# A change to a kernel

A Trainium2 kernel in raw Bass. Each change is traced through the code before it is run; then its result is given, and at the end why.

## The inputs

From the reference program:

~~~python
kernel_name = 'mk_hybrid_d1_jaxref_r8_b96e72'
~~~

The reference program's inputs, by name, type and shape:

~~~text
L0_attn_a_input_data: float32 [16, 256, 128]
L0_attn_a_qk: float32 [128, 128]
L0_attn_a_ov: float32 [128, 128]
L0_attn_b_ln1_g: float32 [128]
L0_attn_b_ln1_b: float32 [128]
L0_attn_b_w_in: float32 [128, 512]
L0_attn_b_w_conv: float32 [256, 4]
L0_attn_b_b_conv: float32 [256]
L0_attn_b_w_xproj: float32 [256, 96]
L0_attn_b_w_dt: float32 [64, 256]
L0_attn_b_b_dt: float32 [256]
L0_attn_b_A_log: float32 [256, 16]
L0_attn_b_Dp: float32 [256]
L0_attn_b_w_out: float32 [256, 128]
L0_attn_b_ln2_g: float32 [128]
L0_attn_b_ln2_b: float32 [128]
L0_attn_b_w_ff1: float32 [128, 512]
L0_attn_b_b_ff1: float32 [512]
L0_attn_b_w_ff2: float32 [512, 128]
L0_attn_b_b_ff2: float32 [128]
L0_ffn_Wg: float32 [128, 8]
L0_ffn_W1: float32 [8, 128, 256]
L0_ffn_W2: float32 [8, 256, 128]
~~~

## The kernel

This version passes the check below. Parts that the changes do not touch are left out, as marked.

~~~python
from contextlib import ExitStack
import concourse.bass as bass
from concourse import mybir
P = 128
ALU = mybir.AluOpType
ACT = mybir.ActivationFunctionType
AX = mybir.AxisListType.X
F32 = mybir.dt.float32
BF16 = mybir.dt.bfloat16
F16 = mybir.dt.float16
I32 = mybir.dt.int32
EPS = 1e-5
# ... lines 13 to 15 left out
class Chain:
    def __init__(self, eng, sem):
        self.eng, self.sem = eng, sem
# ... lines 19 to 29 left out
    def wait(self):
        at = self.base + self.k
        self.eng.wait_ge(self.sem, at if self.i is None else self.i * self.per + at)
# ... lines 33 to 35 left out
def hybrid_kernel(nc, x_in, qk, ov, ln1_g, ln1_b, w_in, w_conv, b_conv, w_xproj, w_dt, b_dt, A_log, Dp, w_out,
                  ln2_g, ln2_b, w_ff1, b_ff1, w_ff2, b_ff2, Wg, W1, W2, out, normed_rows, routed_out):
    B, S, D = x_in.shape
    T = B * S
# ... lines 40 to 44 left out
    RT = NT + E - 1
    TURNS = -(-NT // 3)
    DI, TAPS = w_conv.shape
    NB = DI // P
    N = A_log.shape[1]
# ... lines 50 to 52 left out
    G = 512
    NG = T // G
    GT = G // P
    GB = G // S
    PAD = TAPS - 1
    SP_ = S + PAD
    PR = R + 2 * N
# ... lines 60 to 62 left out
    assert NT * E == 256 and RT % 6 == 3 and NT % 6 == 2 and FF == 2 * DI and TAPS == GT and S == 2 * P
    with ExitStack() as ctx:
        def sb(name, shape, dt=F32):
            return ctx.enter_context(nc.sbuf_tensor(name, shape, dt))
        def sem(name):
            return ctx.enter_context(nc.semaphore(name))
        y_ps = ctx.enter_context(nc.psum_tensor("y_ps", [P, 2, 512], F32))
        bank = [y_ps[:, k, :] for k in range(2)]
        bank += [ctx.enter_context(nc.psum_tensor(f"bank{k}", [P, 512], F32)) for k in range(2, 4)]
        decay_ps = ctx.enter_context(nc.psum_tensor("decay_ps", [P, 2, NB, G], F32))
        bank += [decay_ps[:, s, b, :] for s in range(2) for b in range(NB)]
        bank = [b[:, :] for b in bank]
        X = sb("X", [P, NT, D])
        regions = sb("regions", [P, 4, NB, T])
        r_delta, r_du, r_xm, r_zs = (regions[:, k] for k in range(4))
        delta, du, xm, zs = r_delta, r_du, r_xm, r_zs
        W1s = r_du[:, 0, 0:E * F].rearrange("p (e f) -> p e f", e=E)
        W2s = r_du[:, 0, E * F:2 * E * F].rearrange("p (e c d) -> p e c d", e=E, c=FC)
        conv_sum = r_du[:, 0, 0:2 * G].rearrange("p (s t) -> p s t", s=2)
# ... lines 82 to 89 left out
        couples = flat[:, 2 * NB * T - (E - 1) * 2 * D:2 * NB * T + RT * 2 * D].rearrange("p (k w) -> p k w", w=2 * D)
# ... lines 91 to 102 left out
        wconv_row = early[0:1, 512:512 + TAPS * DI].rearrange("p (k c) -> p k c", k=TAPS)
# ... lines 104 to 106 left out
        def carve(at, *shape):
# ... lines 108 to 111 left out
            v = work[:, at:at + n]
# ... lines 113 to 122 left out
        xsT_t = [carve(4352, G), carve(5504, G)]
        xs = carve(0, 2, GT, P)
        xsT = carve(1024, 2, G)
# ... lines 126 to 153 left out
        proj = carve(0, 2, G)
        pos_part = [carve(4096, NB, G), carve(2048, NB, G)]
        ln_part = [carve(5120, NB, G), carve(3072, NB, G)]
        xaT = carve(2048, B, SP_)
        h = carve(0, 4, NB, G)
        decay = carve(4096, 2, NB, G)
        hT = carve(2048, FFC, G)
        xs_d = carve(4096, GT, P)
        xsT_d = carve(4608, G)
        ident = sb("ident", [P, P])
# ... lines 164 to 173 left out
        diagB = [r_du[:, b, 0:4 * P].rearrange("p (s t) -> p s t", t=P) for b in range(NB)]
        no_rows = r_du[:, 1, 0:N * P // 2]
# ... lines 176 to 207 left out
        win_s = sb("win_s", [P, 2 * DI])
        wfold = sb("wfold", [P, TAPS, DI])
        dBuT1 = sb("dBuT1", [P, GT, DI])
        dBuT = [wfold, dBuT1]
        duT = sb("duT", [P, 2, DI])
        C_bc2 = sb("C_bc2", [P, 2, G])
        C_bc = [C_bc2[:, 0], C_bc2[:, 1], win_s[:, :]]
        B_T = sb("B_T", [P, NT, N])
# ... lines 216 to 219 left out
        bconv_s = sb("bconv_s", [P, NB])
        wconv_s = sb("wconv_s", [P, NB, TAPS])
        wx_s = sb("wx_s", [P, NB, R + 2 * N])
        wdt_s = sb("wdt_s", [R, DI])
        bdt_s = sb("bdt_s", [P, NB])
        Aneg = sb("Aneg", [P, NB, N])
        Dp_s = sb("Dp_s", [P, NB])
        diagD = sb("diagD", [P, NB, P])
        wout_s = sb("wout_s", [P, NB, D])
# ... lines 229 to 231 left out
        yT = [wff[:, :, :].rearrange("p a (k d) -> p (a k) d", d=DI)] * (NG - 1) + [dBuT1[:, :, :]]
# ... lines 233 to 243 left out
        s_weights = sem("s_weights")
# ... lines 245 to 312 left out
        m_z_ps = sem("m_z_ps")
        m_z = sem("m_z")
        m_dt_ps = sem("m_dt_ps")
        m_dt = sem("m_dt")
        m_bt_ps = sem("m_bt_ps")
        m_bt = sem("m_bt")
        s_c_rows = [sem(f"s_c_rows{s}") for s in range(2)]
        m_raw_ps = sem("m_raw_ps")
        m_raw = sem("m_raw")
        m_abs = sem("m_abs")
        m_relu = sem("m_relu")
# ... lines 324 to 329 stand in the diff
        c_scaled = sem("c_scaled")
        s_diag = sem("s_diag")
        c_dBu = sem("c_dBu")
        c_decay = sem("c_decay")
        c_h = sem("c_h")
        s_C = [sem(f"s_C{k}") for k in range(3)]
        c_hC = sem("c_hC")
        c_y = sem("c_y")
        c_yT = sem("c_yT")
        c_yd = sem("c_yd")
        c_gated = sem("c_gated")
        p_out_ps = sem("p_out_ps")
        p_sum = sem("p_sum")
# ... lines 343 to 355 left out
        diag_rows = nc.dram_tensor("diag_rows", (2, P * (N * P + 1)), F32, kind="Internal").ap()
        diag_line = [diag_rows[b:b + 1, 0:P * N * P].rearrange("a (t w) -> (a t) w", w=N * P) for b in range(2)]
        diag_at = [diag_rows[b:b + 1, :].rearrange("a (t w) -> (a t) w", w=N * P + 1)[:, 0:N * P].rearrange(
            "t (n q) -> t n q", q=P)[:, :, 0] for b in range(2)]
        def col(v, axis=1):
            return v.unsqueeze(axis)
        def over_tiles(v):
            return col(v, 2).broadcast_to([P, E, NT])
        def over_experts(v):
            return col(v, 1).broadcast_to([P, E, NT])
        def by_tile(v):
            return v.rearrange("p e j -> p j e")
        c_rows = routed_out[0:N * T // D, :].rearrange("(n a) d -> n (a d)", n=N)
        STEPS = NG * N
        def tokens_of(g):
            return slice(g * G, (g + 1) * G)
        def rows(routed, i):
            return routed[bass.ds(i * (3 * P), 3 * P), :].rearrange("(k p) d -> p k d", p=P)
        def slot(i, kind):
            return i % 2 * 2 * GT + kind * GT
        def apart(eng, semaphore, value):
            eng.wait_ge(semaphore, value)
            eng.sem_inc(s_passed, 1)
        block = ctx.enter_context(nc.Block())
        N_WEIGHTS = 16
        X1_BANK = (3, 1)
        UNFOLDED = NG - 3
        X0_BANK = {NG - 3: 6, NG - 2: 2, NG - 1: 7}
        SUM_LAG = 3
# ... lines 385 to 391 stand in the diff
        TURN_BANK = 4
        LAST_Y_BANK = (7, 5)
        GATE_BANK = 3
        TOKEN_BANK = (0, 2)
        LOGIT_BANK = 4
        HIDDEN_BANK = (2, 6, 7, 1)
        BEHIND = 3
        Y_LAG = 2
        Y_TURNS = (4, 6)
        GATES = (4, 6)
        FIRST = 1
# ... lines 403 to 408 left out
        COUNT_BANK = (3, 1)
# ... lines 410 to 412 left out
        def _(sp):
# ... lines 414 to 418 left out
            sp.dma_start(wg_rows, Wg.rearrange("(a d) e -> a (d e)", a=1).broadcast_to([P, D * E])).then_inc(
# ... lines 420 to 426 left out
            def ld(dst, src):
                sp.dma_start(dst, src).then_inc(s_weights, 16)
            with nc.allow_non_contiguous_dma(reason="small weights"):
# ... lines 430 to 441 left out
                ld(Dp_s[:, :], Dp.rearrange("(b p) -> p b", p=P))
# ... lines 443 to 445 left out
            for b in range(2):
                sp.dma_start(diag_line[b].rearrange("t (h w) -> t h w", h=2),
                             col(no_rows).broadcast_to([P, 2, N * P // 2])).then_inc(s_diag_rows, 16)
# ... lines 449 to 451 left out
            def diagonals(four):
                g, k = four // FOURS, four % FOURS
                if four > 1:
                    sp.wait_ge(c_dBu, 4 * (four - 1))
                if k == 0 and g > 1:
                    sp.wait_ge(s_diag_rows, 16 * (4 + len(SCATTER_TURNS) * (g - 1)))
# ... lines 458 to 473 left out
            for g in range(NG):
                sp.wait_ge(m_dt, g + 1)
                sp.dma_start(c_rows[:, tokens_of(g)], proj[R + N:PR, g % 2]).then_inc(s_c_rows[g % 2], 16)
                if g == 4:
                    sp.wait_ge(s_diag_rows, 32)
                    sp.wait_ge(m_bt, 2)
                    for ahead in range(2):
                        scattered_b(ahead, slice(0, N))
            sp.wait_ge(s_diag_rows, 64)
            sp.wait_ge(c_uT_ps, 2)
            diagonals(0)
            for s in range(2):
                sp.wait_ge(s_c_rows[s], 16 * NG // 2)
            for m in range(STEPS):
# ... lines 488 to 499 stand in the diff
                    sp.dma_start(wff2_s, w_ff2.rearrange("(c p) d -> p c d", p=P)).then_inc(s_ff, 16)
                    sp.dma_start(bff2_s, b_ff2.rearrange("(a d) -> a d", a=1).broadcast_to([P, D])).then_inc(s_ff, 16)
            sp.wait_ge(c_uT_ps, NG * 2)
            sp.wait_ge(c_dBu, STEPS)
            experts(1)
            for g in range(NG):
                a, b = g * GT, (g + 1) * GT
                sp.wait_ge(d_x, g + 1)
                sp.dma_start(both_tiles[:, a:b, D:2 * D], X[:, a:b, :]).then_inc(s_rows, 16)
            sp.wait_ge(ffn[1].turn.xs, 1)
            sp.dma_start(both_tiles[:, :, 0:D], XN).then_inc(kept, 16)
            sp.wait_ge(s_out, 16 * NT)
        @block.gpsimd
        def _(pool):
# ... lines 514 to 520 left out
            ch.step(pool.memset(ident[:, :], 0.0))
            ch.link(pool.memset(mask[:, :], 0.0))
            ch.step(pool.affine_select(out=ident[:, :], in_=ident[:, :], compare_op=ALU.not_equal, fill=1.0, base=0,
# ... lines 524 to 568 left out
            def routed(f):
                pool.wait_ge(f.source, f.n)
                pool.wait_ge(f.kept, 16 * f.n)
                for i in range(TURNS):
                    if i > 1:
                        pool.wait_ge(f.x_ps, i - 1)
                    for s in range(min(3, NT - i * 3)):
                        k = i * 3 + s
                        pool.indirect_dma_start(out=xin[:, i % 2, s, :], out_offset=None, in_=normed_rows,
                                                in_offset=bass.IndirectOffsetOnAxis(ap=source[:, k:k + 1],
                                                                                    axis=0)).then_inc(f.loaded[i % 2], 16)
                pool.wait_ge(f.stored, 16 * (RT // 3 + 1))
                for j in range(NT):
                    pool.indirect_dma_start(out=Y[:, j, :], out_offset=None, in_=routed_out,
                                            in_offset=bass.IndirectOffsetOnAxis(ap=pos[:, j:j + 1],
# ... lines 584 to 598 stand in the diff
                pool.tensor_tensor(h[:, m % 4], h[:, m % 4], col(C_bc[m % 3]).broadcast_to([P, NB, G]),
                                   ALU.mult).then_inc(c_hC, 1)
            pool.wait_ge(s_ff, 48)
            for g in range(NG):
                pool.wait_ge(p_xa, g + 1)
                pool.tensor_tensor(X[:, g * GT:(g + 1) * GT, :], X[:, g * GT:(g + 1) * GT, :],
                                   col(bff2_s, 1).broadcast_to([P, GT, D]), ALU.add).then_inc(p_biased, 1)
                if g == 0:
                    slot_tables()
            f = ffn[1]
            pool.wait_ge(s_rows, 16 * NG)
            pool.wait_ge(f.source, 2)
# ... lines 611 to 623 left out
        def _(act):
            ch = Chain(act, a_chain)
            A = nc.scalar.activation
            act.preload_act_table(ACT.Exp)
            def attend(n, c=0):
# ... lines 629 to 631 left out
                if has(-1):
                    act.wait_ge(a_pT_ps, n + c)
                    A(pT_a[:, 1 - s], bank[1][:, 0:384], ACT.Copy).then_inc(a_pT, 1)
                if has(0):
                    act.wait_ge(a_max, (n * 2) + (2 * c + 2))
                    A(pr_a[:, s, 0:P], sc_a[:, s, 0:P], ACT.Exp, scale=-1.0, bias=nmax[:, s, 0:1],
                      accum_out=psum_e[:, s, 0:1])
                    A(pr_a[:, s, P:P + S], sc_a[:, s, P:P + S], ACT.Exp, scale=-1.0, bias=nmax[:, s, 1:2],
                      accum_out=psum_e[:, s, 1:2]).then_inc(a_exp, 1)
                if has(1):
                    act.wait_ge(a_uv_ps, n + (c + 2))
                    A(uv_a[:, 1 - s, 0:S], bank[3 - s][:, 0:S], ACT.Copy).then_inc(a_uv, 1)
                    if has(-1):
                        act.wait_ge(a_out_ps, n + c)
                    A(uv_a[:, 1 - s, S:2 * S], bank[3 - s][:, S:2 * S], ACT.Copy)
# ... lines 647 to 651 left out
            def tokens_turned(g):
                act.wait_ge(ffn[0].turn.ps, g + 1)
                A(xsT_t[g % 2], bank[TOKEN_BANK[g % 2]], ACT.Copy).then_inc(ffn[0].turn.xT, 1)
            def kept_logits(g):
                f = ffn[0]
                act.wait_ge(f.logits, g + 1)
                A(logits_s[:, :, g * GT:(g + 1) * GT],
                  bank[LOGIT_BANK][:, 0:GT * WIDE].rearrange("p (q w) -> p w q", w=WIDE)[:, 0:E, :],
                  ACT.Copy).then_inc(f.logits_s, 1)
# ... lines 661 to 672 left out
            def route_ffn(f):
                act.wait_ge(f.shifted, f.n)
                A(pe, pe, ACT.Exp).then_inc(f.exps, 1)
                def normed(start, n):
                    for j in range(start, min(start + n, NT)):
                        last = A(XN[:, j, :], X[:, j, :], ACT.Identity, scale=rs[:, j:j + 1], bias=nmr[:, j:j + 1])
# ... lines 679 to 682 left out
                A(key_scaled, key_high, ACT.Copy, scale=float(1 << LOW)).then_inc(f.signs, 1)
                for k in range(DIGITS):
                    act.wait_ge(f.tried, tries_made(k))
                    with nc.allow_low_precision(reason="even sums up to 256 are exact"):
                        A(reached[:, 2], key_high if k < HIGH_DIGITS else key_rest, ACT.Sign, scale=-1.0,
# ... lines 688 to 690 left out
                def tiles(i):
                    for s in range(3):
                        act.wait_ge(f.h_ps, i * 3 + (s + 1))
                        A(rhT[:, s], bank[s][:, 0:F], ACT.Gelu).then_inc(f.h, 1)
# ... lines 695 to 698 left out
                def turned_tiles(i):
                    n = min(3, NT - i * 3)
                    act.wait_ge(f.x_ps, i + 1)
                    A(final_xT[:, i * 3 + E - 1:i * 3 + E - 1 + n, :],
                      bank[6][:, 0:n * P].rearrange("p (s t) -> p s t", s=n), ACT.Copy).then_inc(last_xT, 1)
# ... lines 704 to 709 left out
            act.wait_ge(s_weights, 16 * (N_WEIGHTS - 1))
            ch.link(A(Aneg[:, :, :], Aneg[:, :, :], ACT.Exp))
            ch.link(A(Aneg[:, :, :], Aneg[:, :, :], ACT.Copy, scale=-1.0))
            act.preload_act_table(ACT.Silu)
            def second_block(g):
                act.wait_ge(m_conv, g + 1 + max(0, g - UNFOLDED))
                A(xm[:, 1, g * G:(g + 1) * G], conv_sum[:, g % 2], ACT.Silu, bias=bconv_s[:, 1:2]).then_inc(m_x1, 1)
                if g >= UNFOLDED:
                    act.wait_ge(m_conv, g + 2 + g - UNFOLDED)
                    A(xm[:, 0, tokens_of(g)], xm[:, 0, tokens_of(g)], ACT.Silu, bias=bconv_s[:, 0:1]).then_inc(m_xc, 1)
            def turned_group(g):
                act.wait_ge(m_turn.ps, g + 1)
                A(xaT[:, g * GB:(g + 1) * GB, PAD:SP_], bank[0].rearrange("p (q t) -> p q t", q=GB), ACT.Identity,
                  scale=g1[:, 0:1], bias=b1[:, 0:1]).then_inc(m_turn.xT, 1)
            def mixer_rows(g):
# ... lines 725 to 727 left out
                for q in range(ACT_ROWS if g == 0 else GT):
                    j = g * GT + q
                    last = A(xs[:, g % 2, q, :], X[:, j, :], ACT.Identity, scale=rs2[:, j:j + 1],
                             bias=nmr2[:, j:j + 1])
                last.then_inc(m_turn.xs, 1)
            act.wait_ge(s_prepared, 2 + NB)
# ... lines 734 to 736 left out
            for g in range(NG):
                at = slice(g * G, (g + 1) * G)
                if g < UNFOLDED:
                    turned_group(g + 1)
                    act.wait_ge(m_xc_ps, g + 1)
                    A(xm[:, 0, at], bank[2], ACT.Silu, bias=bconv_s[:, 0:1]).then_inc(m_xc, 1)
# ... lines 743 to 745 left out
                A(conv_sum[:, g % 2], bank[X1_BANK[g % 2]], ACT.Copy, scale=wconv_s[:, 1, PAD:TAPS]).then_inc(m_taps, 1)
                if g >= UNFOLDED:
                    act.wait_ge(m_xc_ps, g + 1)
                    A(xm[:, 0, at], bank[X0_BANK[g]], ACT.Copy, scale=wconv_s[:, 0, PAD:TAPS]).then_inc(m_taps, 1)
# ... lines 750 to 752 left out
                for b in range(NB):
                    last = A(zs[:, b, at], bank[4 + b], ACT.Silu)
# ... lines 755 to 759 left out
            def folded(g):
                s = g % 2
                if g > 1:
                    act.wait_ge(m_delta, g - 1)
                act.wait_ge(m_raw_ps, g + 1)
                A(ln_part[s][:, 1], bank[5 + 2 * s], ACT.Abs, bias=bdt_s[:, 1:2]).then_inc(m_abs, 1)
                ch.step(A(ln_part[s][:, 0], bank[4 + 2 * s], ACT.Abs, bias=bdt_s[:, 0:1]))
                A(pos_part[s][:, 0], bank[4 + 2 * s], ACT.Relu, bias=bdt_s[:, 0:1]).then_inc(m_raw, 1)
            def softened(g):
                s = g % 2
                act.wait_ge(m_abs, g + 1)
# ... lines 771 to 782 stand in the diff
                    act.wait_ge(c_yd, NB * g)
                A(yT[g], y_ps[:, :, :].rearrange("p a (k d) -> p (a k) d", d=DI), ACT.Copy).then_inc(c_yT, 1)
            def kept_sum(g):
                act.wait_ge(p_out_ps, g + 1)
                A(xm[:, 0, tokens_of(g)], bank[3], ACT.Copy).then_inc(p_sum, 1)
            def scaled(m):
                g, n = m // N, m % N
# ... lines 790 to 796 stand in the diff
                    last = A(dBuT[m % 2][:, k, :], at, ACT.Copy, scale=B_T[:, g * GT + k, n:n + 1])
                last.then_inc(c_scaled, 1)
            folded(0)
            second_block(NG - 1)
            act.preload_act_table_set("natural_log_exp_and_others")
            softened(0)
            def decayed(m):
                g, n = m // N, m % N
                if m > 1:
                    act.wait_ge(c_h, m - 1)
                if m == N:
                    act.wait_ge(m_delta, NG)
                for b in range(NB):
                    d = delta[:, b, tokens_of(g)].rearrange("p (q t) -> p q t", q=GB)[:, :, 1:S]
                    o = decay[:, m % 2, b, :].rearrange("p (q t) -> p q t", q=GB)[:, :, 1:S]
                    last = A(o, d, ACT.Exp, scale=Aneg[:, b, n:n + 1])
                last.then_inc(c_decay, 1)
            for g in range(1, NG):
# ... lines 815 to 821 stand in the diff
                    act.wait_ge(m_bt, NG)
                    decayed(0)
            act.wait_ge(m_bt, NG + 1)
            for m in range(STEPS):
                g, n = m // N, m % N
                if m > 0:
# ... lines 828 to 837 stand in the diff
            kept_sum(NG - 2)
            act.wait_ge(c_dBu, STEPS)
            turned_y(NG - 1)
            f = ffn[1]
            def mixed_rows(g):
                act.wait_ge(d_factors, g + 1)
                for q in range(GT):
                    at = slot(g, 0) + q
                    last = A(xs_d[:, q, :], XA[:, g * GT + q, :], ACT.Identity, scale=rs2[:, at:at + 1],
                             bias=nmr2[:, at:at + 1])
                last.then_inc(d_turn.xs, 1)
            def mixed_turned(g):
                act.wait_ge(d_turn.ps, g + 1)
                A(xsT_d, bank[5], ACT.Identity, scale=g2[:, 0:1], bias=b2[:, 0:1]).then_inc(d_turn.xT, 1)
            def hidden(g):
                for c in range(FFC):
                    act.wait_ge(d_h_ps, g * FFC + (c + 1))
                    A(hT[:, c], bank[HIDDEN_BANK[c]], ACT.Gelu_apprx_tanh, bias=bff1_s[:, c:c + 1]).then_inc(d_h, 1)
            def tokens_turned(g):
                act.wait_ge(f.turn.ps, g + 1)
                A(xsT[:, 1], bank[TURN_BANK], ACT.Copy).then_inc(f.turn.xT, 1)
            def kept(g):
                act.wait_ge(f.logits, g + 1)
                A(logits_s[:, :, g * GT:(g + 1) * GT],
                  bank[3][:, 0:GT * WIDE].rearrange("p (q w) -> p w q", w=WIDE)[:, 0:E, :],
                  ACT.Copy).then_inc(f.logits_s, 1)
# ... lines 864 to 866 left out
            for g in range(NG):
                hidden(g)
                if g == 1:
                    kept_sum(NG - 1)
# ... lines 871 to 883 left out
        def _(dve):
            V = nc.vector
            ch = Chain(dve, v_chain)
            def norm_factors(at=slice(0, NT), n=NT, kinds=slice(0, 1)):
                st, k = stats[:, at, :], kinds.stop - kinds.start
                mean, half = mean2[:, at], var4[:, at]
                v, t, r, o = vv[:, 0:k, at], t32[:, 0:k, at], factor[:, kinds, at], offset[:, kinds, at]
# ... lines 891 to 911 left out
                ch.link(V.scalar_tensor_tensor(out=o, in0=col(mean).broadcast_to([P, k, n]), scalar=-0.5,
# ... lines 913 to 975 left out
            def route_ffn(f, n):
# ... lines 977 to 993 left out
                def three(v):
                    return v.broadcast_to([P, 3])
# ... lines 996 to 1025 left out
                V.tensor_tensor(thr_row.bitcast(I32), low_i[:, :].broadcast_to([P, P]),
                                high_i[:, :].broadcast_to([P, P]), ALU.bitwise_or).then_inc(f.to_turn, 1)
# ... lines 1028 to 1058 left out
                ch.link(totals_scan(one_c[:, 0:1].broadcast_to([P, E * NT])))
# ... lines 1060 to 1070 left out
                def hot_places(q):
                    V.tensor_tensor(hot_place[:, q], places,
                                    col(place_b[:, q * R8:(q + 1) * R8], 1).broadcast_to([P, P, R8]),
                                    ALU.is_equal).then_inc(f.hot_place, 1)
                halves = (NT // R8 // 2, NT, R8)
                for half in range(2):
                    at = slice(half * halves[0], (half + 1) * halves[0])
                    def each(v):
                        return col(v.rearrange("p (q r) -> p q r", r=R8)[:, at], 2).broadcast_to([P, *halves])
                    V.tensor_tensor(hot_tile[:, at], col(tiles_k, 1).broadcast_to([P, *halves]), each(tile_b),
                                    ALU.is_equal).then_inc(f.hot_tile, 1)
                    dve.wait_ge(f.hot_tile, f.n * 2 - 1 + half)
                    with nc.allow_low_precision(reason="whole numbers from -2048 to 2047"):
                        V.tensor_tensor(tile_ids[:, at], hot_tile[:, at], each(token_no[:, :]),
                                        ALU.mult).then_inc(f.tile_ids, 1)
                    for q in range(at.start, at.stop):
# ... lines 1087 to 1096 left out
                ch.link(V.tensor_tensor(kcmp[:, :, :], col(e8i[:, 0:E - 1]).broadcast_to([P, RT, E - 1]),
# ... lines 1098 to 1137 left out
            def last_layer(f):
                ch.link(V.tensor_tensor(gate_rest, gate[:, :], gate_part[:, 0], ALU.subtract))
                wide = (NT // R8, RT, R8)
                def over_couples(v):
                    return col(v.rearrange("p (q r) -> p q r", r=R8), 2).broadcast_to([P, *wide])
                ch.step(V.tensor_copy(gate_part[:, 1], gate_rest))
                ch.link(V.tensor_tensor(hot_couple, col(couples_k, 1).broadcast_to([P, *wide]), over_couples(couple_b),
# ... lines 1145 to 1172 left out
                parts = bank[GATE_BANK][:, 0:3 * RT].rearrange("p (c k) -> p c k", c=3)
                ch.link(V.tensor_copy(gate_of, parts[:, 0]))
                for c in range(1, 3):
                    ch.link(V.tensor_tensor(gate_of, gate_of, parts[:, c], ALU.add))
# ... lines 1177 to 1195 left out
            dve.wait_ge(s_weights, 16 * (N_WEIGHTS - 1))
            dve.wait_ge(s_conv_ps, 1)
            V.tensor_tensor(wfold[:, :, 0:P], col(win_s[:, 0:P]).broadcast_to([P, TAPS, P]),
                            bank[6].rearrange("p (k c) -> p k c", k=TAPS), ALU.mult).then_inc(s_prepared, 1)
            for b in range(NB):
                V.tensor_scalar(diagD[:, b, :], ident[:, :], Dp_s[:, b:b + 1], None, ALU.mult).then_inc(
# ... lines 1202 to 1224 left out
            def later_taps(g):
                dve.wait_ge(m_taps, g + 1 + max(0, g - UNFOLDED))
                taps_of(conv_sum[:, g % 2], bank[X1_BANK[g % 2]], 1).then_inc(m_conv, 1)
                if g >= UNFOLDED:
                    dve.wait_ge(m_taps, g + 2 + g - UNFOLDED)
                    taps_of(xm[:, 0, tokens_of(g)], bank[X0_BANK[g]], 0).then_inc(m_conv, 1)
# ... lines 1231 to 1258 left out
            def second_relu(g):
                s = g % 2
                dve.wait_ge(m_abs, g + 1)
                V.tensor_scalar(pos_part[s][:, 1], bank[5 + 2 * s], bdt_s[:, 1:2], 0.0, ALU.add,
                                ALU.max).then_inc(m_relu, 1)
            def kept_b(g):
                dve.wait_ge(m_bt_ps, g + 1)
                V.tensor_copy(B_T[:, g * GT:(g + 1) * GT, :],
                              bank[BC_BANK][:, 0:GT * PR].rearrange("p (q r) -> p q r", r=PR)[:, :, R:R + N]).then_inc(
                                  m_bt, 1)
            def soft(g):
                at = tokens_of(g)
                dve.wait_ge(m_relu, g + 1)
                dve.wait_ge(m_soft, g + 1)
# ... lines 1273 to 1278 stand in the diff
            for g in range(1, NG):
                second_relu(g - 1)
# ... lines 1281 to 1291 stand in the diff
                if m > 3:
                    dve.wait_ge(c_y, m - 3)
                elif m == 2:
                    dve.wait_ge(m_delta, NG)
                V.tensor_tensor_scan(h[:, m % 4].rearrange("p b t -> p (b t)"),
                                     decay[:, m % 2].rearrange("p b t -> p (b t)"),
                                     decay_ps[:, m % 2].rearrange("p b t -> p (b t)"), 0.0, ALU.mult,
                                     ALU.add).then_inc(c_h, 1)
            def gated(g, b):
                dve.wait_ge(c_yd, NB * g + (b + 1))
                V.tensor_tensor(xm[:, b, tokens_of(g)], bank[3], zs[:, b, tokens_of(g)], ALU.mult).then_inc(c_gated, 1)
            second_relu(NG - 1)
            kept_b(NG - 1)
            ch.step(V.tensor_scalar(gate[:, :], rs, 1.0, None, ALU.add))
            for s in range(2):
                dve.wait_ge(s_c_rows[s], 16 * NG // 2)
# ... lines 1308 to 1313 stand in the diff
            def mixed(g):
                dve.wait_ge(p_sum, g + 1)
                for q in range(GT):
                    j = g * GT + q
                    ch.step(V.scalar_tensor_tensor(out=XA[:, j, :], in0=X[:, j, :], scalar=rs[:, j:j + 1],
                                                   in1=xm[:, 0, j * P:(j + 1) * P], op0=ALU.mult, op1=ALU.add))
                for q in range(GT):
                    j = g * GT + q
                    last = V.scalar_tensor_tensor(out=X[:, j, :], in0=X[:, j, :], scalar=gate[:, j:j + 1],
                                                  in1=xm[:, 0, j * P:(j + 1) * P], op0=ALU.mult, op1=ALU.add)
                last.then_inc(p_xa, 1)
# ... lines 1325 to 1327 left out
            def factors_of(i):
# ... lines 1329 to 1335 left out
                if i >= BEHIND:
                    at, tiles = slot(i, 1), slice((i - BEHIND) * GT, (i - BEHIND + 1) * GT)
                    ch.step(V.tensor_copy(rs[:, tiles], rs2[:, at:at + GT]))
                    ch.step(V.tensor_copy(nmr[:, tiles], nmr2[:, at:at + GT]))
# ... lines 1340 to 1366 left out
        def _(pe_):
            mm, tr = nc.tensor.matmul, nc.tensor.transpose
# ... lines 1369 to 1371 left out
            def turned_scores(n, c=0):
                r = 1 - (n + c) % 2 if isinstance(n, int) else 1 - c % 2
                pe_.wait_ge(a_exp, n + c)
                for k in range(3):
                    last = tr(bank[1][:, k * P:(k + 1) * P], pr_a[:, r, k * P:(k + 1) * P], ident[:, :])
                last.then_inc(a_pT_ps, 1)
            def weighted(n, c=0):
# ... lines 1379 to 1382 left out
                mm(bank[6 + r][:, 0:P], pT_a[:, r, 0:P], v[0], start=True, stop=True)
                mm(bank[6 + r][:, P:S], pT_a[:, r, P:2 * P], v[0], start=True, stop=False)
                mm(bank[6 + r][:, P:S], pT_a[:, r, 2 * P:3 * P], v[1], start=False, stop=True).then_inc(a_out_ps, 1)
            def attend(n, c=0):
# ... lines 1387 to 1390 left out
                if has(2):
# ... lines 1392 to 1394 left out
                    for k in range(2):
                        last = tr(bank[0][:, k * P:(k + 1) * P], xn_a[:, s, k, :], ident[:, :])
                    last.then_inc(a_xT_ps, 1)
                if has(0):
                    pe_.wait_ge(a_uv, n + (c + 1))
                    mm(bank[4 + s][:, 0:P], uv_a[:, s, 0:P], xT_a[:, s, 0:P], start=True, stop=True)
                    mm(bank[4 + s][:, P:P + S], uv_a[:, s, P:S], xT_a[:, s, :], start=True,
# ... lines 1402 to 1404 left out
                if has(1):
                    pe_.wait_ge(a_xT, n + (c + 2))
                    mm(bank[2 + r][:, 0:S], qk_s[:, :], xT_a[:, r], start=True, stop=True)
                    for k in range(2):
                        last = mm(bank[2 + r][:, S + k * P:S + (k + 1) * P], xT_a[:, r, k * P:(k + 1) * P],
# ... lines 1410 to 1418 left out
            def tokens_turned(g):
# ... lines 1420 to 1423 left out
                for q in range(GT):
                    last = tr(bank[TOKEN_BANK[g % 2]][:, q * P:(q + 1) * P], X[:, g * GT + q, :], ident[:, :])
                last.then_inc(f.turn.ps, 1)
            def logits(g):
# ... lines 1428 to 1431 left out
                for q in range(GT):
                    last = mm(bank[LOGIT_BANK][:, q * WIDE:(q + 1) * WIDE], xsT_t[g % 2][:, q * P:(q + 1) * P],
# ... lines 1434 to 1452 left out
            pe_.wait_ge(s_weights, 16 * (N_WEIGHTS - 1))
            def last_layer(f):
                pe_.sem_inc(f.y, 2)
                def turned_tiles(i):
# ... lines 1457 to 1460 left out
                    for s in range(n):
                        last = tr(bank[6][:, s * P:(s + 1) * P], final_rows[:, i * 3 + s, 0:D], ident[:, :])
                    last.then_inc(f.x_ps, 1)
                turned_tiles(0)
                for j in range(NT):
# ... lines 1466 to 1468 left out
                    last = mm(bank[GATE_BANK][:, 0:3 * RT], hot_place[:, q, :, r], gate_hot[:, :, q, :, r],
                              start=(j == 0), stop=(j == NT - 1))
                last.then_inc(last_gate_ps, 1)
                for i in range(RT // 3):
# ... lines 1473 to 1478 left out
                    for s in range(3):
                        rows_of = final_xT[:, bass.ds(behind[s] + (i * 3 + s), 1), :].rearrange("p a t -> p (a t)")
                        for c in range(FC):
                            last = mm(bank[s][:, c * P:(c + 1) * P], W1x[:, s, c * P:(c + 1) * P], rows_of,
# ... lines 1483 to 1487 left out
                    for s in range(3):
                        pe_.wait_ge(f.h, i * 3 + (s + 1))
                        for c in range(FC):
                            last = mm(bank[LAST_Y_BANK[i % 2]][:, s * P:(s + 1) * P], rhT[:, s, c * P:(c + 1) * P],
# ... lines 1492 to 1494 left out
            def kept_busy(times):
                flags = flag_b[:, :, :].rearrange("p e j -> p (e j)")
                for _ in range(times):
                    mm(bank[UNREAD_BANK][:, 0:E * NT], ones_b[:, :], flags, start=True, stop=True)
            def route_ffn(f, n):
                def counted_from(k):
                    mm(bank[COUNT_BANK[k % 2]][:, 0:3], ones_b[:, :], to_signs[:, :], start=True, stop=False,
                       skip_group_check=True)
                pe_.wait_ge(f.to_turn, 1)
                for h in range(2):
                    last = tr(bank[4][:, h * P:(h + 1) * P],
                              prob.rearrange("p e (j h) -> p h (e j)", h=2)[:, h], ident[:, :])
                last.then_inc(f.turned, 1)
                counted_from(0)
                for k in range(DIGITS):
                    at = bank[COUNT_BANK[k % 2]]
                    pe_.wait_ge(f.signs, k + 2)
                    pe_.wait_ge(f.flags, k + 1)
                    mm(at[:, 0:3], same_expert[:, :], n_below[:, :], start=False, stop=True,
                       skip_group_check=True).then_inc(f.counts, 1)
# ... lines 1515 to 1517 left out
                tr(bank[4][:, 0:P], thr_row, ident[:, :]).then_inc(f.turned, 1)
                flags = flag_b[:, :, :].rearrange("p e j -> p (e j)")
                pe_.wait_ge(f.flags, DIGITS + 1)
                mm(bank[1][:, 0:E * NT], ones_b[:, :], flags, start=True, stop=True)
                mm(bank[0][:, 0:E * NT], not_before_b[:, :], flags, start=True, stop=False).then_inc(f.counts, 1)
                pe_.wait_ge(f.flags, DIGITS + 2)
                mm(bank[0][:, 0:E * NT], ones_b[:, :], over_tiles(cnt_b[:, :]), start=False, stop=True).then_inc(
                    f.counts, 1)
                pe_.wait_ge(f.flags, DIGITS + 3)
                mm(bank[1][:, 0:E * NT], ones_b[:, :], flags, start=True, stop=True)
                mm(bank[0][:, 0:E * NT], not_before_b[:, :], flags, start=True, stop=True).then_inc(f.counts, 1)
                for j in range(NT):
# ... lines 1530 to 1533 left out
                    last = mm(bank[2][:, 0:NT], hot_place[:, q, :, r], tile_ids[:, q, :, r],
# ... lines 1535 to 1542 left out
                def turned_tiles(m, u, turned=3):
                    pe_.wait_ge(f.loaded[u], m * 48 + 16 * turned)
                    for s in range(turned):
                        last = tr(bank[6][:, s * P:(s + 1) * P], xin[:, u, s, :], ident[:, :])
                    last.then_inc(f.x_ps, 1)
                def tiles(m, u, turned=3):
# ... lines 1549 to 1552 left out
                    for s in range(3):
                        rows_of = sorted_xT[:, bass.ds(i * 3 + s + behind[s], 1), :].rearrange("p a t -> p (a t)")
                        for c in range(FC):
                            last = mm(bank[s][:, c * P:(c + 1) * P], W1x[:, s, c * P:(c + 1) * P], rows_of,
# ... lines 1557 to 1561 left out
                    for s in range(3):
                        pe_.wait_ge(f.h, i * 3 + (s + 1))
                        for c in range(FC):
                            last = mm(bank[7][:, s * P:(s + 1) * P], rhT[:, s, c * P:(c + 1) * P],
# ... lines 1566 to 1576 left out
            for k in range(TAPS):
                last = mm(bank[6][:, k * P:(k + 1) * P], ones_row[0:1, :], wconv_row[0:1, k, 0:P], start=True,
                          stop=True)
            last.then_inc(s_conv_ps, 1)
            pe_.wait_ge(s_prepared, 2 + NB)
            def turned_group(turn, g):
# ... lines 1583 to 1587 left out
                for q in range(GT):
                    last = tr(bank[0][:, q * P:(q + 1) * P], xs[:, g % 2, q, :], ident[:, :])
# ... lines 1590 to 1592 left out
            def project(g):
# ... lines 1594 to 1597 left out
                for b in range(NB):
                    last = mm(bank[g % 2][0:PR, :], wx_s[:, b, :], xm[:, b, tokens_of(g)], start=(b == 0),
                              stop=(b == NB - 1))
                last.then_inc(m_dt_ps, 1)
            def in_proj(g):
# ... lines 1603 to 1605 left out
                if g < UNFOLDED:
                    for k in range(TAPS):
                        last = mm(bank[2], wfold[:, k, 0:P], xaT[:, seqs, k:k + S], start=(k == 0),
# ... lines 1609 to 1615 left out
                mm(bank[X1_BANK[g % 2]], win_s[:, P:2 * P], xaT[:, seqs, PAD:SP_], start=True,
                   stop=True).then_inc(m_x1_ps, 1)
                if g >= UNFOLDED:
                    mm(bank[X0_BANK[g]], win_s[:, 0:P], xaT[:, seqs, PAD:SP_], start=True,
# ... lines 1620 to 1623 left out
                for b in range(NB):
                    last = mm(bank[4 + b], win_s[:, DI + b * P:DI + (b + 1) * P], xaT[:, seqs, PAD:SP_],
# ... lines 1626 to 1633 left out
            def to_raw(g):
                if g == 0:
                    pe_.wait_ge(m_z, NG + 1)
                pe_.wait_ge(m_dt, g + 1)
                pe_.wait_ge(m_raw, g + 1)
                if g > 1:
                    pe_.wait_ge(m_relu, g - 1)
                for b in range(NB):
                    last = mm(bank[4 + g % 2 * 2 + b], wdt_s[:, b * P:(b + 1) * P], proj[0:R, g % 2], start=True,
                              stop=True)
                last.then_inc(m_raw_ps, 1)
            def turned_bc(g):
# ... lines 1646 to 1652 stand in the diff
                last.then_inc(m_bt_ps, 1)
            def turned_tile(into, g, k):
                for b in range(NB):
                    last = tr(into[:, k % 2 * DI + b * P:k % 2 * DI + (b + 1) * P],
                              du[:, b, g * G + k * P:g * G + (k + 1) * P], ident[:, :])
                return last
            def turned_du(g):
                pe_.wait_ge(m_du, g + 1)
                if g < 2:
                    pe_.wait_ge(m_bt, NG - 2 if g == 0 else NG + 1)
                else:
                    pe_.wait_ge(c_gated, NB * (g - 1))
                turned_tile(bank[3], g, 2)
                turned_tile(bank[3], g, 3).then_inc(c_uT_ps, 1)
            def kept_du(g):
                if g > 0:
                    pe_.wait_ge(c_scaled, g * N)
                turned_tile(bank[DU_BANK], g, 0)
                turned_tile(bank[DU_BANK], g, 1).then_inc(c_uT_ps, 1)
            def turned_dBu(m):
                pe_.wait_ge(c_scaled, m + 1)
                if m > 1:
                    pe_.wait_ge(c_h, m - 1)
                else:
                    pe_.wait_ge(m_raw, NG + 1 + m)
                    pe_.wait_ge(m_relu, NG - 1 + m)
                g = m // N
                for k in range(GT - 1):
                    for b in range(NB):
# ... lines 1682 to 1688 stand in the diff
                              diagB[m // 4 % 2][:, m % 4, :], start=True, stop=True)
                last.then_inc(c_dBu, 1)
            def summed(m):
                g, n = m // N, m % N
                pe_.wait_ge(c_hC, m + 1)
                if n == 0 and g > 0:
                    pe_.wait_ge(c_yT, g)
                for k in range(GT):
                    for b in range(NB):
                        at = k % 2 * DI + b * P
                        last = mm(bank[k // 2][:, at:at + P], h[:, m % 4, b, k * P:(k + 1) * P], ident[:, :],
# ... lines 1700 to 1722 stand in the diff
                        last = mm(bank[3][:, q * P:(q + 1) * P], xm[:, b, j * P:(j + 1) * P], wout_s[:, b, :],
                                  start=(b == 0), stop=(b == NB - 1))
                if half == 1:
                    last.then_inc(p_out_ps, 1)
            to_raw(0)
            pe_.wait_ge(m_conv, 2 * NG - 1 - UNFOLDED)
            for g in range(NG):
                if g + 1 < NG:
# ... lines 1731 to 1741 stand in the diff
                if g + 1 < NG and n == N - 1:
                    kept_du(g + 1)
                if m < STEPS:
                    turned_dBu(m)
                if g + 1 < NG and n == DU_TURN:
                    turned_du(g + 1)
                if m >= SUM_LAG:
                    summed(m - SUM_LAG)
                if 0 < g < NG and n in Y_TURNS:
                    y_of(g - 1, Y_TURNS.index(n))
                if 0 < g < NG and n in OUT_TURNS:
                    out_proj(g - 1, OUT_TURNS.index(n))
            def mixed_turned(g):
                pe_.wait_ge(d_turn.xs, g + 1)
                for q in range(GT):
                    last = tr(bank[5][:, q * P:(q + 1) * P], xs_d[:, q, :], ident[:, :])
                last.then_inc(d_turn.ps, 1)
            def hidden(g):
                pe_.wait_ge(d_turn.xT, g + 1)
                for c in range(FFC):
                    mm(bank[HIDDEN_BANK[c]], wff1_s[:, c * P:(c + 1) * P], xsT_d, start=True,
                       stop=True).then_inc(d_h_ps, 1)
            def dense_out(g):
                pe_.wait_ge(d_x, g)
                for q in range(GT):
                    for c in range(FFC):
                        if q == 0:
                            pe_.wait_ge(d_h, g * FFC + (c + 1))
                        last = mm(bank[0][:, q * P:(q + 1) * P], hT[:, c, q * P:(q + 1) * P], wff2_s[:, c, :],
                                  start=(c == 0), stop=(c == FFC - 1))
                last.then_inc(d_y_ps, 1)
            def tokens_turned(g):
# ... lines 1774 to 1776 left out
                for q in range(GT):
                    last = tr(bank[TURN_BANK][:, q * P:(q + 1) * P], X[:, g * GT + q, :], ident[:, :])
                last.then_inc(ffn[1].turn.ps, 1)
            def logits(g):
# ... lines 1781 to 1783 left out
                else:
                    pe_.wait_ge(p_sum, NG)
                for q in range(GT):
                    last = mm(bank[3][:, q * WIDE:(q + 1) * WIDE], xsT[:, 1, q * P:(q + 1) * P], Wg_s[:, :],
# ... lines 1788 to 1836 left out
~~~

## The check

Each version is built for the chip and then run in the instruction-level simulator with its race detector on. The run must end, and the outputs must be finite and agree with the reference within bounds. A version can fail by a data race, a semaphore race, a deadlock, NaN or inf, wrong values, a read of memory that it has not written, or a refusal by the build. The simulator fills memory that was never written with NaN and refuses most reads of bytes that still belong to an earlier tile. The race detector takes semaphore waits and drains, with what follows from them, as order. Queue order serves between TensorE's matmuls and transposes, except in the row-tile case below; on another engine it does not order a compute instruction's write after an earlier compute instruction's read, whatever the distance. It also counts as data races, when nothing orders them, two engines on one PSUM bank and 32-partition quadrant, reads included; two matmuls from different row tiles of one tiling mode into one bank and quadrant; and two Pool instructions in which different Q7 cores both read or both write the same 16 partitions, the cores being counted from each operand's start partition. A wait on an engine's compute instruction covers its earlier compute instructions. Most reads of SBUF or PSUM bytes last written under another tensor's name are refused, padding included.

## Change 1, to the kernel above

~~~diff
--- before.py
+++ after.py
@@ -324,6 +324,7 @@
         m_soft = sem("m_soft")
         m_delta = sem("m_delta")
         m_du = sem("m_du")
+        m_through = sem("m_through")
         s_diag_rows = sem("s_diag_rows")
         c_uT_ps = sem("c_uT_ps")
         c_uT = sem("c_uT")
@@ -385,7 +386,8 @@
         DU_TURN = 10
         DU_BANK = 2
         BC_BANK = 3
-        SCATTER_TURNS = (2, 4, 6, 8)
+        SCATTER_TURNS = (2, 5, 7, 10)
+        THROUGH_TURN = 5
         FOURS = N // 4
         OUT_TURNS = (14, 15)
         SUM_TURN = 1
@@ -488,12 +490,12 @@
                 g, n = m // N, m % N
                 if m > 2:
                     sp.wait_ge(c_hC, m - 2)
+                sp.dma_start(C_bc[m % 3], c_rows[n:n + 1, tokens_of(g)].broadcast_to([P, G])).then_inc(s_C[m % 3], 16)
                 if n % 4 == 0 and m + 4 < STEPS:
                     diagonals(m // 4 + 1)
                 if 0 < g < NG - 1 and n in SCATTER_TURNS:
                     k = SCATTER_TURNS.index(n) * 4
                     scattered_b(g + 1, slice(k, k + 4))
-                sp.dma_start(C_bc[m % 3], c_rows[n:n + 1, tokens_of(g)].broadcast_to([P, G])).then_inc(s_C[m % 3], 16)
                 if g == NG - 1 and n == Y_TURNS[1] + 4:
                     sp.wait_ge(c_yd, NB * (NG - 1))
                     sp.dma_start(wff1_s, w_ff1).then_inc(s_ff, 16)
@@ -584,15 +586,11 @@
                                                                                 axis=0)).then_inc(
                                                 first_gathered[j] if j < GT else gathered[j // GT - 1], 16)
             routed(ffn[0])
-            last_soft, parts = tokens_of(NG - 1), (NG - 1) % 2
-            pool.wait_ge(m_delta, NG - 1)
-            pool.wait_ge(m_relu, NG)
-            pool.wait_ge(m_soft, NG)
-            pool.tensor_tensor(delta[:, :, last_soft], pos_part[parts], ln_part[parts], ALU.add).then_inc(m_delta, 1)
-            pool.wait_ge(m_delta, NG)
-            pool.wait_ge(m_du, NG - 1)
-            pool.tensor_tensor(du[:, :, last_soft], delta[:, :, last_soft], xm[:, :, last_soft],
-                               ALU.mult).then_inc(m_du, 1)
+            pool.wait_ge(s_weights, 16 * (N_WEIGHTS - 1))
+            for g in range(NG - 1):
+                pool.wait_ge(m_du, g + 1)
+                pool.tensor_tensor(xm[:, :, tokens_of(g)], xm[:, :, tokens_of(g)],
+                                   col(Dp_s[:, :], 2).broadcast_to([P, NB, G]), ALU.mult).then_inc(m_through, 1)
             for m in range(STEPS):
                 pool.wait_ge(c_h, m + 1)
                 pool.wait_ge(s_C[m % 3], 16 * (m // 3 + 1))
@@ -771,12 +769,6 @@
                 ch.wait()
                 ch.link(A(ln_part[s], ln_part[s], ACT.Exp, scale=-1.0))
                 A(ln_part[s], ln_part[s], ACT.Ln, bias=one_c[:, 0:1]).then_inc(m_soft, 1)
-            def turned_du(g):
-                act.wait_ge(c_uT_ps, g * 2 + 1)
-                A(duT[:, g % 2], bank[3][:, 0:DI], ACT.Copy)
-                if g > 1:
-                    act.wait_ge(c_dBu, (g - 1) * N)
-                A(dBuT[g % 2][:, GT - 1, :], bank[3][:, DI:2 * DI], ACT.Copy).then_inc(c_uT, 1)
             def turned_y(g):
                 act.wait_ge(c_y, (g + 1) * N)
                 if g > 0:
@@ -790,7 +782,7 @@
                 if m > 1:
                     act.wait_ge(c_dBu, m - 1)
                 if n == 0:
-                    act.wait_ge(c_uT, g + 1)
+                    act.wait_ge(c_uT, 2 * g + 2)
                     act.wait_ge(c_uT_ps, g * 2 + 2)
                 for k in range(GT - 1):
                     at = bank[DU_BANK][:, k * DI:(k + 1) * DI] if k < 2 else duT[:, g % 2]
@@ -815,7 +807,6 @@
                 folded(g)
                 softened(g)
                 if g == NG - 2:
-                    turned_du(0)
                     act.wait_ge(m_bt, 1)
                     scaled(0)
                     act.wait_ge(m_delta, NG - 1)
@@ -828,10 +819,6 @@
                     decayed(m)
                 if m + 1 < STEPS:
                     scaled(m + 1)
-                if g + 1 < NG and n == DU_TURN:
-                    turned_du(g + 1)
-                if g > 1 and n == SUM_TURN:
-                    kept_sum(g - 2)
                 if g > 0 and n == Y_LAG:
                     turned_y(g - 1)
             act.preload_act_table(ACT.Gelu_apprx_tanh)
@@ -1273,6 +1260,12 @@
                 V.tensor_tensor(delta[:, :, at], pos_part[g % 2], ln_part[g % 2], ALU.add).then_inc(m_delta, 1)
                 dve.wait_ge(m_delta, g + 1)
                 V.tensor_tensor(du[:, :, at], delta[:, :, at], xm[:, :, at], ALU.mult).then_inc(m_du, 1)
+            def kept_last(g):
+                dve.wait_ge(c_uT_ps, g * 2 + 1)
+                V.tensor_copy(duT[:, g % 2], bank[3][:, 0:DI]).then_inc(c_uT, 1)
+                if g > 1:
+                    dve.wait_ge(c_dBu, (g - 1) * N)
+                V.tensor_copy(dBuT[g % 2][:, GT - 1, :], bank[3][:, DI:2 * DI]).then_inc(c_uT, 1)
             projected(0)
             later_taps(NG - 1)
             projected(1)
@@ -1281,11 +1274,16 @@
                 if g + 1 < NG:
                     kept_b(g - 1)
                     projected(g + 1)
+                    if g == NG - 2:
+                        kept_last(0)
                     soft(g - 1)
                 else:
                     soft(g - 1)
                     kept_b(g - 1)
             V.memset(decay[:, :, :, 0:G:S], 0.0).then_inc(m_bt, 1)
+            def kept_sum(g):
+                dve.wait_ge(p_out_ps, g + 1)
+                V.tensor_copy(xm[:, 0, tokens_of(g)], bank[3]).then_inc(p_sum, 1)
             def scan(m):
                 dve.wait_ge(c_dBu, m + 1)
                 dve.wait_ge(c_decay, m + 1)
@@ -1308,6 +1306,12 @@
             for m in range(STEPS):
                 g, n = m // N, m % N
                 scan(m)
+                if m == 0:
+                    soft(NG - 1)
+                if g > 1 and n == SUM_TURN:
+                    kept_sum(g - 2)
+                if g + 1 < NG and n == DU_TURN:
+                    kept_last(g + 1)
                 if g > 0 and n in GATES:
                     gated(g - 1, GATES.index(n))
             f = ffn[1]
@@ -1646,7 +1650,7 @@
                 if g > 0:
                     pe_.wait_ge(m_bt, g)
                 if g == NG - 2:
-                    pe_.wait_ge(c_uT, 1)
+                    pe_.wait_ge(c_uT, 2)
                 for k in range(GT):
                     last = tr(bank[BC_BANK][:, k * PR:(k + 1) * PR], proj[0:PR, g % 2, k * P:(k + 1) * P],
                               ident[0:PR, 0:PR])
@@ -1682,7 +1686,7 @@
                         tr(decay_ps[:, m % 2, b, k * P:(k + 1) * P], dBuT[m % 2][:, k, b * P:(b + 1) * P],
                            ident[:, :])
                 if m % N == 0:
-                    pe_.wait_ge(c_uT, g + 1)
+                    pe_.wait_ge(c_uT, 2 * g + 2)
                 pe_.wait_ge(s_diag, 16 * (m // 4 + 1))
                 for b in range(NB):
                     last = mm(decay_ps[:, m % 2, b, G - P:G], dBuT[g % 2][:, GT - 1, b * P:(b + 1) * P],
@@ -1700,23 +1704,31 @@
                                   start=(n == 0 and at == 0), stop=(n == N - 1), is_transpose=True,
                                   skip_group_check=True)
                 last.then_inc(c_y, 1)
+                if n == THROUGH_TURN and g < NG - 1:
+                    pe_.wait_ge(m_through, g + 1)
+                    for k in range(GT):
+                        for b in range(NB):
+                            at = k % 2 * DI + b * P
+                            mm(bank[k // 2][:, at:at + P], xm[:, b, g * G + k * P:g * G + (k + 1) * P], ident[:, :],
+                               start=False, stop=False, is_transpose=True, skip_group_check=True)
             def y_of(g, b):
                 pe_.wait_ge(c_yT, g + 1)
                 if b == 0:
-                    pe_.wait_ge(c_uT, min(g + 2, NG))
+                    pe_.wait_ge(c_uT, 2 * min(g + 2, NG))
                     if g > 0:
                         pe_.wait_ge(p_sum, g)
                 else:
                     pe_.wait_ge(c_gated, NB * g + b)
-                mm(bank[3], diagD[:, b, :], xm[:, b, tokens_of(g)], start=True, stop=False, skip_group_check=True)
+                if g == NG - 1:
+                    mm(bank[3], diagD[:, b, :], xm[:, b, tokens_of(g)], start=True, stop=False, skip_group_check=True)
                 for k in range(GT):
-                    last = mm(bank[3][:, k * P:(k + 1) * P], yT[g][:, k, b * P:(b + 1) * P], ident[:, :], start=False,
-                              stop=True, is_transpose=True, skip_group_check=True)
+                    last = mm(bank[3][:, k * P:(k + 1) * P], yT[g][:, k, b * P:(b + 1) * P], ident[:, :],
+                              start=(g < NG - 1 and k == 0), stop=True, is_transpose=True, skip_group_check=True)
                 last.then_inc(c_yd, 1)
             def out_proj(g, half):
                 if half == 0:
                     pe_.wait_ge(c_gated, NB * (g + 1))
-                    pe_.wait_ge(c_uT, min(g + 3, NG))
+                    pe_.wait_ge(c_uT, 2 * min(g + 3, NG))
                 for q in range(half * GT // 2, (half + 1) * GT // 2):
                     j = g * GT + q
                     for b in range(NB):
@@ -1731,11 +1743,12 @@
                     project(g + 1)
                 if g == 1:
                     pe_.wait_ge(m_conv, 2 * NG - UNFOLDED)
-                if g > 0:
+                if 0 < g < NG - 1:
                     to_raw(g)
                 if g == NG - 2:
                     turned_du(0)
                     kept_du(0)
+                    to_raw(NG - 1)
                 turned_bc(g)
             for m in range(STEPS + SUM_LAG):
                 g, n = m // N, m % N
~~~

### Trace

1. The hunks, in order.
   - New semaphore `m_through`.
   - `SCATTER_TURNS` becomes (2, 5, 7, 10), and `THROUGH_TURN = 5` is new.
   - SP: the `C_bc` load moves ahead of `diagonals` and `scattered_b`.
   - Pool: the last group's `delta` and `du` go. In their place `xm` is multiplied by `Dp_s` for groups 0 to NG-2.
   - ACT: `turned_du` and the in-loop `kept_sum` go, and `scaled` waits `c_uT` at 2g+2.
   - DVE: gains `kept_last` (two `c_uT` increments), `kept_sum`, and `soft(NG-1)` after scan 0.
   - PE: `c_uT` thresholds double. `summed` adds transposes of `xm` into banks 0 and 1. `y_of` drops `diagD` except for the last group. `to_raw(NG-1)` moves before `turned_bc(NG-2)`.

2. Sizes. `NT * E == 256`, `NT % 6 == 2` and `RT % 6 == 3` fit NT=32, E=8, RT=39. So NG=8, GT=4, UNFOLDED=5. `OUT_TURNS = (14, 15)` and four scatters of four fit N=16, so STEPS=128.

3. Scatters. Group g+1 is scattered in group g at turns 2, 5, 7, 10. The first `diagonals` of group g+1 is issued at turn 12 and waits 16*(4+4g). For group 2 that is 128: two zero fills, two ahead, four scatters. All are issued by turn 10, so the wait is met. The first scatter stays at turn 2, so no slot is overwritten earlier than before. The body of `scattered_b` is left out.

4. `C_bc` load. It still follows `sp.wait_ge(c_hC, m - 2)`, which covers Pool's read of `C_bc[m % 3]` at step m-3. For m=2 the target is `win_s`; the last PE read of it precedes `c_uT_ps` 2, which SP has awaited. Closed.

5. Pool scaling of `xm`. Who still needs unscaled `xm`? `project(g)` on PE precedes `m_dt`, raw, `m_delta` and `m_du`. The `du` product is what increments `m_du`, and Pool waits `m_du` g+1. Both reads are ordered before the write. `Dp_s` is covered by the same `s_weights` value that DVE takes before building `diagD`. Operands are all SBUF with common start partitions, [P, NB, G], which suits GpSimd. `m_du` reaches 7 with `soft(6)`, which needs nothing from Pool, so the loop ends before the first `c_hC`.

6. D term. `summed(m)` at n=5, g<7, waits `m_through` g+1 and transposes `xm` chunk (k, b) into `bank[k // 2][:, at:at+P]`, the same place and orientation as `h`. The bank's start is only at n=0, at=0. The Trainium skill's PSUM page says a write without the first flag adds where the bit is set; it limits the never-accumulating transpose to 1- and 2-byte elements, and `regions` is fp32. The new matmuls come after `c_y` of step n=5 but before that of n=15, which is what `turned_y` awaits. So yT holds the sum plus D*xm. For group 7 Pool does not scale, `summed` does not add, and `y_of` keeps `diagD`. Each group gets the term exactly once.

7. `y_of` start. For g<7 the transpose at k=0 has start; it clears the bits of the whole bank (all quadrants written). k=1..3 have start False and clear bits, so they overwrite disjoint columns. With b=1 the same holds after `c_gated`. For g=7 the diag matmul starts all 512 columns and the transposes add. Correct.

8. Rewriting of `xm`. `gated(g, b)` waits `c_yd`, which PE raises after the added reads, and those followed Pool's write. `kept_sum` writes after `p_out_ps`, which follows the reads of `out_proj`. Ordered.

9. `c_uT` counts. `kept_last` adds 2 per group, 16 in all. `scaled` at group g waits 2g+2, `turned_dBu` the same. `y_of(g)` waits 2*min(g+2, 8) and `out_proj(g)` 2*min(g+3, 8). Take group 3: turned_du(4) at turn 10, kept_last(4) gives 10; `out_proj(2)` at turn 14 waits 10. Bank 3 is read before it is overwritten. y_of(0) waits 4, given by kept_last(1) in group 0.

10. Does the ACT-to-DVE move lose an order on `duT`? DVE writes `duT[:, g % 2]` after `c_uT_ps` 2g+1. PE issued that after `turned_dBu((g-1)*16+10)`, which waited `c_scaled` (g-1)*16+11, so ACT's reads for group g-2 are over. Column GT-1 of `dBuT` waits `c_dBu` (g-1)*16. For g=0 it is `wfold`, whose conv matmuls precede `c_uT_ps` 1 on PE. Closed.

11. Startup cycle? PE at g=6 does project(7), to_raw(6), turned_du(0), kept_du(0), to_raw(7), turned_bc(6). DVE at g=6 does second_relu(5), kept_b(5), projected(7), kept_last(0), soft(5).
    - turned_du(0) needs `m_bt` 6, kept_b(5), which comes earlier.
    - to_raw(7) needs `m_dt` 8 (projected(7)), `m_raw` 8 and `m_relu` 6. The wait g+1 for a two-bank ring, with totals of 10 awaited by `turned_dBu(1)`, means two early increments; 8 is folded(5). All precede.
    - ACT after softened(6) runs scaled(0), needing `c_uT` 2 from kept_last(0), then `m_delta` 7 from soft(6), whose `m_abs` and `m_soft` 7 are already given.
    - turned_bc(6) waits `c_uT` 2. No cycle shows. Waits inside `project` and `projected` are left out.

12. `soft(7)` after scan 0. It reads `pos_part[1]` at 2048 and `ln_part[1]` at 3072, which are `h[2]` and `h[3]`. Scan 0 writes `h[0]`. Could scan 2 overwrite before the read ends? It waits `m_delta` 8, the completion of that add. decay slots lie at 4096 and above. `decayed(16)` waits `m_delta` 8, and turned_du(7) waits `m_du` 8 at step 106; both are long served. Scan 0 itself needs `c_dBu` 1: `m_raw` 9 and `m_relu` 7, free of soft(7).

13. `kept_sum` split. DVE gives `p_sum` 1 to 6, ACT 7 and 8. ACT's kept_sum(6) waits `p_out_ps` 7; PE reached it past y_of(6), which waits `p_sum` 6. So the two engines' increments are ordered. DVE at step 16g+1 waits out_proj(g-2), issued at PE step 16(g-1)+15, which depends on `gated` at n=6 earlier. No cycle. The next writer of bank 3, y_of(g-1), waits `p_sum` g-1.

14. `m_delta` and `m_du` now have one incrementer, DVE. ACT's last write to `dBuT1`, `turned_y(7)`, follows `c_dBu` 128, which covers kept_last(7) too.

15. Weighing. The riskiest new access is Pool's in-place write of `xm`, closed by `pool.wait_ge(m_du, g + 1)` and `pe_.wait_ge(m_through, g + 1)`. Next is `duT` on DVE, closed through `c_scaled` and `c_uT_ps`. No fault is found in the printed lines; what remains is in hidden waits. The forecast is that the version passes.

Verdict before the run: it passes the check (chance of passing: 86 in 100).

### Result

The version passed the check.

## Why change 1 passed

A near version deadlocked:

~~~text
DeadlockException: Deadlock detected!
simulate(): machine quiescent with 33 timeline(s) still parked — deadlock:
  core 0 I-146: parked on SemWait { wait: SyncWait { sync_type: semaphore, id: 238, ant_name: Some("c_hC"), wait_mode: sem_ge_imm, wait_value: Some(1), wait_reg: None }, receive_overhead_ns: 0 }
  core 0 I-1942: parked on SemWait { wait: SyncWait { sync_type: semaphore, id: 232, ant_name: Some("c_dBu"), wait_mode: sem_ge_imm, wait_value: Some(5), wait_reg: None }, receive_overhead_ns: 8 }
[cut]
~~~

From that version to this one:

~~~diff
--- before.py
+++ after.py
@@ -587,5 +587,5 @@
                                                 first_gathered[j] if j < GT else gathered[j // GT - 1], 16)
             routed(ffn[0])
-            pool.wait_ge(s_weights, 16 * N_WEIGHTS)
+            pool.wait_ge(s_weights, 16 * (N_WEIGHTS - 1))
             for g in range(NG - 1):
                 pool.wait_ge(m_du, g + 1)
~~~

The easiest place to break was the new Pool block, which stands before Pool's step loop. `pool.wait_ge(s_weights, 16 * (N_WEIGHTS - 1))` asks for 240, the value that ACT, DVE and PE also await. DVE takes it before reading `Dp_s` for `diagD`, so it is both reachable and enough for Pool's read of `Dp_s`.

The near version differs only in that line and asks for 256. Its message fits a Pool queue that never leaves it. With no Pool step, `c_hC` stays 0. PE issues `turned_dBu(3)` and likely parks in `summed(0)` on `pe_.wait_ge(c_hC, m + 1)`, value 1. SP's wait at m=3 has the same value. DVE then likely parks in `scan(4)` on `c_dBu` 5, which `turned_dBu(4)` would give.

The rule comes from the code and the message: a wait must not exceed what its semaphore reaches without the waiter's own later work. Whether 256 is never reached, or comes only behind this point, lies in left-out lines.

The scaling itself is held by `pool.wait_ge(m_du, g + 1)` before the write and `pe_.wait_ge(m_through, g + 1)` before PE reads.

On a chip. No chip run of this version is shown, and a pass in the simulator leaves that open.

The trace in hindsight. The forecast was right. Step 5 decided it: it matched Pool's `s_weights` value to DVE's wait before `diagD`, and found that `m_du` 7 needs nothing from Pool. Steps 3, 6, 9, 10, 11 and 13 close other risks, and their counts hold on recount: 128 for the scatter wait, 16 for `c_uT`, 8 from `folded(5)`, `p_sum` 6 before ACT adds.

Step 3 leaves `scattered_b` open, and step 11 leaves open waits in `project` and `projected`. The pass settles those doubts for the simulator. Step 5 did not ask whether a larger `s_weights` value could be met, which is the near version's fault.

To carry over. When an engine gains a wait on a shared load semaphore ahead of its main loop, compare the awaited value with the one that other engines already pass before reading the same buffer, and check that reaching it needs nothing behind the new wait.
